# A change to a kernel

A Trainium2 kernel in raw Bass. Each change is traced through the code before it is run; then its result is given, and at the end why.

## The inputs

From the reference program:

~~~python
kernel_name = 'mk_gnn_preln_d4_gnn_r8_5c6352'
~~~

The reference program's inputs, by name, type and shape:

~~~text
x: float32 [3750, 256]
src: int32 [63750]
dst: int32 [63750]
edge_attr_64: float32 [63750, 64]
edge_type_8: int32 [63750]
L0_gnn_conv_weights: float32 [8, 4, 256, 64]
L0_gnn_attn_l: float32 [8, 4, 64]
L0_gnn_attn_r: float32 [8, 4, 64]
L0_gnn_h_bias: float32 [256]
L1_gnn_W: float32 [256, 10]
L1_gnn_bias: float32 [10]
L1_gnn_cluster_emb: float32 [10, 256]
L2_gnn_eps: float32 []
L2_gnn_ee_w1: float32 [64, 256]
L2_gnn_ee_b1: float32 [256]
L2_gnn_ee_w2: float32 [256, 256]
L2_gnn_ee_b2: float32 [256]
L2_gnn_w1: float32 [256, 1024]
L2_gnn_b1: float32 [1024]
L2_gnn_g1: float32 [1024]
L2_gnn_be1: float32 [1024]
L2_gnn_w2: float32 [1024, 1024]
L2_gnn_b2: float32 [1024]
L2_gnn_g2: float32 [1024]
L2_gnn_be2: float32 [1024]
L2_gnn_w3: float32 [1024, 256]
L2_gnn_b3: float32 [256]
L2_gnn_bn_g: float32 [256]
L2_gnn_bn_b: float32 [256]
L3_gnn_gamma: float32 [256]
L3_gnn_beta: float32 [256]
L3_gnn_W_l: float32 [256, 256]
L3_gnn_b_l: float32 [256]
L3_gnn_W_r: float32 [256, 256]
~~~

## The kernel

This version passes the check below. Parts that the changes do not touch are left out, as marked.

~~~python
from contextlib import ExitStack
import concourse.bass as bass
from concourse import mybir
P = 128
F32 = mybir.dt.float32
BF16 = mybir.dt.bfloat16
I32 = mybir.dt.int32
ALU = mybir.AluOpType
ACT = mybir.ActivationFunctionType
AX = mybir.AxisListType.X
DVE = mybir.EngineType.DVE
PE = mybir.EngineType.PE
# ... lines 13 to 26 left out
def gnn(nc, x, src, dst, edge_attr, edge_type, conv_w, attn_l, attn_r, h_bias, gcn_w, gcn_b, cluster,
        eps, ee_w1, ee_b1, ee_w2, ee_b2, w1, b1, g1, be1, w2, b2, g2, be2, w3, b3, bn_g, bn_b,
        gamma, beta, w_l, b_l, w_r, out):
    N, D = x.shape
    E = src.shape[0]
    R, H, _, DH = conv_w.shape
    RH = R * H
    K = gcn_w.shape[1]
    HID = w1.shape[1]
    ED = edge_attr.shape[1]
    KH = HID // P
    NT = -(-N // P)
    NJ = NT // 2
    NTAIL = N - (NT - 1) * P
    NPAD = NT * P
    LB, LT = 4, 125
    T = LB * LT
# ... lines 44 to 47 left out
    AW = NPAD + 40
    assert D == 2 * P and R * D == 2048 and NT % 2 == 0 and AW >= N + P and T * P >= E and EFULL == T - 2
    RW = D + H
    NB = 20
    NS = T // NB
# ... lines 53 to 59 left out
    NE = T // 4
# ... lines 61 to 64 left out
    with ExitStack() as ctx:
# ... lines 66 to 69 left out
        PS = ctx.enter_context(nc.psum_tensor("PS", [P, 8, 512], F32))
        X = sb("X", [P, NT, D])
        SUMS = sb("SUMS", [P, 5, AW])
        SL = sb("SL", [P, 10, D])
        OHB = sb("OHB", [P, 1280])
        AL = sb("AL", [P, 2048])
        BG = sb("BG", [P, 15872])
        DREL = sb("DREL", [P, T + 5])
# ... lines 78 to 82 left out
        IOTA = sb("IOTA", [P, P])
        IOTP = sb("IOTP", [P, 2])
        EPSC = sb("EPSC", [P, 1])
        W1A = sb("W1A", [ED + 1, D])
        EW2 = sb("EW2", [P, 2, D])
        GW = sb("GW", [P, 2, K])
        CE = sb("CE", [K, D])
        CW = sb("CW", [P, K])
        GB = sb("GB", [P, K])
        STAT = sb("STAT", [P, 2, 12])
        XST = sb("XST", [P, NT, 6])
        MV = sb("MV", [P, NT, 2])
        RS = sb("RS", [P, NT])
        NBI = sb("NBI", [P, NT])
        DG = sb("DG", [P, NT])
        COL = sb("COL", [P, 16])
        COL8 = sb("COL8", [P, 4, KH])
        SM = sb("SM", [P, 2, 8])
# ... lines 101 to 104 left out
        ACC, HS = SUMS[:, 0:3, :], SUMS[:, 3:5, :]
        AG = SUMS[:, 1:3, :]
        DEG = SUMS[:, 0, :]
        B2C, B1C, CSUM, CB2, SC2 = COL[:, 0:2], COL[:, 2:4], COL[:, 4:6], COL[:, 6:8], COL[:, 8:9]
        ACF = ACC.rearrange("p a n -> p (a n)")
        HSF = HS.rearrange("p a n -> p (a n)")
# ... lines 111 to 122 left out
        TM = HSF[:, 0:T * R].rearrange("p (t r) -> p t r", r=R)
        OHT = HSF[:, 4000:5280].bitcast(BF16).rearrange("p (h q e) -> p h q e", h=2, q=2)
        ELS = HSF[:, 6560:6560 + NT * RH].rearrange("p (t r) -> p t r", r=RH)
        CONT = SLF[0:HB_, 0:1614].bitcast(BF16)[:, 0:NS * (P + 1)].rearrange("p (b e) -> p b e", b=NS)
        HB = SLF[:, 1664:1664 + D]
        EXT = SLF[:, 1920:1920 + 2 * NB * (H + 1)].rearrange("p (i k c) -> p i k c", i=2, k=NB)
        SEL = SLF[0:HB_, 2120:2504].rearrange("p (c n) -> p c n", c=3)
        ET = HSF[:, 0:HB_]
        FS, MX, GX = (HSF[0:HB_, 128 + P * i:256 + P * i] for i in range(3))
# ... lines 132 to 140 stand in the diff
        SAME = HSF[:, 5000:5128].bitcast(BF16).rearrange("p (i n) -> p i n", i=2)
        BROW = OHB[0:1, 320:320 + T]
        RING = BG[:, 0:3 * NB * RW].rearrange("p (i k n) -> p i k n", i=3, k=NB)
        HT = BG[:, 0:2 * NPAD].rearrange("p (c n) -> p c n", c=2)
        SA = BG[:, 2 * NPAD:15872]
        RB = SA[:, 6144:6784].bitcast(BF16).rearrange("p (h e) -> p h e", h=2)
        QR = SA[0:1, 6784:6784 + T].bitcast(I32)
        TMP = OHB[:, 0:10 * RH].rearrange("p (h n) -> p h n", h=2)
        ER = SA[:, 2048:2048 + NT * RH]
        ERB = SA[:, 3200:3200 + (NT + 1) * 3 * RH // 2].bitcast(BF16)
# ... lines 151 to 156 stand in the diff
        EAT = [BG[0:ED + 1, 14336 + 512 * i:14848 + 512 * i].rearrange("p (k n) -> p k n", k=4) for i in range(2)]
        HM = [AL[:, 1024 * i:1024 * i + 1024].rearrange("p (k n) -> p k n", k=4) for i in range(2)]
        FIRST = BG[0:LT, 3584:3584 + LB * NPAD // 2].bitcast(BF16).rearrange("p (b n) -> p b n", b=LB)
        OWN, OWNR = (BG[0:LT, 11264 + LB * K * i:11264 + LB * K * (i + 1)].rearrange("p (b k) -> p b k", b=LB)
                     for i in range(2))
        OWN3 = BG[0:LT, 11344:11344 + LB * K3 // 2].bitcast(BF16).rearrange("p (b a k) -> p b a k", b=LB, a=3)
        TILE0 = BG[0:LT, 11404:11404 + NT]
        ZOWN = BG[:, 11464:11464 + NT * K].rearrange("p (t k) -> p t k", k=K)
        YS = BG[:, 12300:12300 + NT * K3 // 2].bitcast(BF16).rearrange("p (t a k) -> p t a k", a=3, k=K)
        Y = BG[:, 12800:12800 + NT * K].rearrange("p (t k) -> p t k", k=K)
# ... lines 167 to 198 left out
        S = {}
        def s(name):
            if name not in S:
                S[name] = sem(name)
            return S[name]
        AGG_BANKS = [0, 1, 3, 7]
        a_set = [sem(f"a_set{k}") for k in range(4)]
        rows_in = [sem(f"rows_in{k}") for k in range(3)]
        PE_MARKS = {n: i + 1 for i, n in enumerate((
# ... lines 208 to 214 stand in the diff
        PS_FIRST, PS_LAST = (PS[0:1, 4, i * H * (NB + 1):(i + 1) * H * (NB + 1)] for i in range(2))
# ... lines 216 to 221 stand in the diff
            n = adj(p, g, t)
            eng.wait_ge(s(f"a_in{n % NR}"), 16 * (n // NR + 1))
            return AR[p][n % NR]
# ... lines 225 to 227 left out
        def pairs(eng, step=None, per=0):
# ... lines 229 to 240 left out
        def ring(t):
            return SL[:, t % 10, :]
        def bc(ap, shape):
            return ap.broadcast_to(shape)
# ... lines 245 to 248 left out
        def _(sp):
            def load(dst_ap, src_ap, name):
                sp.dma_start(dst_ap, src_ap).then_inc(s(name), 16)
            def row(ap, n):
                return ap.partition_broadcast(n)
            sp.wait_ge(s("edge_pads"), 4)
# ... lines 255 to 268 left out
            sp.wait_ge(s("x_tail_zero"), 1)
# ... lines 270 to 289 left out
            sp.wait_ge(s("dve_mark"), DVE_MARKS["relq_ready"])
            load(rel_d.rearrange("(b t e) -> t b e", b=LB, e=P), RELQ.rearrange("t (b e) -> t b e", b=LB), "rel_out")
            sp.wait_ge(s("n0_tp"), NT)
            load(HB, row(h_bias, P), "hb_in")
            sp.wait_ge(s("rel_out"), 16)
            with sp.Fori(0, IT) as u:
                for h in range(2):
                    sp.wait_ge(s("oht_ready"), 2 * u + h + 1)
                    load(RB[:, h, :], rel_d[bass.ds((10 * u + 5 * h) * P, 5 * P)].partition_broadcast(P), f"rb_in{h}")
            sp.wait_ge(s("zero_ready"), 1)
# ... lines 300 to 306 stand in the diff
                n = min(4, EFULL - 4 * v)
                load(EA[v % 3][:, 0:n, :], edge_attr[4 * v * P:(4 * v + n) * P, :].rearrange("(k p) f -> p k f", p=P),
                     f"ea_in{v % 3}")
                if n < 4:
                    load(EA[v % 3][0:ETAIL, n, :], edge_attr[EFULL * P:E, :], f"ea_in{v % 3}")
            def adjacency(p, g, t):
                n, (c0, w) = adj(p, g, t), GROUPS[g]
                if n >= NR:
                    sp.wait_ge(s("a_used"), n - NR + 1)
# ... lines 316 to 322 left out
            for k in range(4):
                sp.wait_ge(a_set[k], 16 * len(range(k, TR, 4)))
            sp.wait_ge(s("dve_mark"), DVE_MARKS["y_ready"])
            adjacency_from(0, 0, every)
            adjacency_from(1, 0, NR)
            sp.wait_ge(s("a_used"), every)
            load(W1S, w1.rearrange("(c p) n -> p c n", p=P), "mlp_in")
            for q in range(NT // 5):
                adjacency_from(1, max(NR, 5 * q - 5), 5 * q)
                sp.wait_ge(s("n2_hr"), 5 * q + 5)
# ... lines 333 to 346 left out
            for c, used in ((5, 24), (6, 26), (7, 29)):
                sp.wait_ge(s("a_used"), 2 * every - NT + used)
                w2_rows(c)
            sp.wait_ge(s("a_used"), 2 * every)
            sp.wait_ge(s("mlp_in"), 16)
            load(W3S, w3.rearrange("(c p) n -> p c n", p=P), "mlp_in")
            for i in range(2):
                sp.wait_ge(s(f"h2_out{i}"), 16 * 3)
            for j in pairs(sp):
                for i in range(2):
                    sp.wait_ge(s(f"h2r_free{i}"), j + 1)
# ... lines 358 to 363 left out
            for i in range(2):
                sp.wait_ge(s(f"m_y{i}"), NJ)
            adjacency_from(2, 3, every)
            for q in range(NT // 5):
                sp.wait_ge(s("o_ready"), 5 * q + 5)
# ... lines 369 to 371 left out
            sp.wait_ge(s("out"), 16 * (NT // 5 + 1))
            for i in range(2):
                sp.wait_ge(s(f"stage_out{i}"), 16 * NJ)
        @block.gpsimd
        def _(pool):
# ... lines 377 to 384 left out
            def gather_feat(table):
                for t in range(T):
                    if t >= 3 * NB:
                        pool.wait_ge(s("agg_ps"), t - 3 * NB + 1 + 20)
# ... lines 389 to 392 left out
            pool.wait_ge(s("n0_tp"), NT)
# ... lines 394 to 401 left out
            pool.wait_ge(s("dve_mark"), DVE_MARKS["er_all"])
# ... lines 403 to 408 left out
            pool.wait_ge(s("a_zero"), 16 * NT)
            for t in range(TR):
                if t % MOST == 0:
# ... lines 412 to 421 stand in the diff
                ).then_inc(a_set[t % 4], 16)
            pool.wait_ge(s("l3_d"), 7 * (NJ - 1) + 1)
            pool.memset(SG, 0.0).then_inc(s("acc_zero"), 1)
        @block.scalar
        def _(act):
            step = Steps(act, s("act_steps"))
            def rstd(l):
                act.wait_ge(s("norm_stats"), l + 1)
                act.activation(RS[:, :], MV[:, :, 1], ACT.Sqrt, bias=EPSC[:, 0:1]).then_inc(s("norm_sqrt"), 1)
                act.wait_ge(s("norm_scale"), l + 1)
# ... lines 432 to 444 stand in the diff
            for t in range(NT):
                i = t % 2
                if t >= 2:
                    act.wait_ge(s(f"stage_out{i}"), 16 * (t // 2))
                act.activation(STAGE[:, i, :, D:RW], ELS[:, t, :].rearrange("p (r h) -> p r h", r=R),
                               ACT.Copy).then_inc(s("tab_el"), 1)
                for q in range(4):
                    act.wait_ge(s("tab_ps"), 4 * t + q + 1)
                    act.activation(STAGE[:, i, 2 * q:2 * q + 2, 0:D], PS[:, 4 + q, :].rearrange("p (r n) -> p r n", r=2),
                                   ACT.Copy).then_inc(s("tab_free"), 1)
# ... lines 455 to 460 left out
            act.activation(ACF, bc(EPSC[:, 0:1], [P, 3 * AW]), ACT.Copy, scale=0.0).then_inc(s("acc_zero"), 1)
# ... lines 462 to 464 left out
            def soft_take(b):
                act.wait_ge(s("ex_ps"), b + 1)
                act.activation(EXT[:, b % 2, :, 1:H + 1].rearrange("p k h -> p h k"),
                               PS_EX.rearrange("p (h k) -> p h k", h=H), ACT.Copy).then_inc(s("ex_sb"), 1)
# ... lines 469 to 471 left out
            for b in range(NS):
                act.wait_ge(s("ex_sb"), b + 1)
                for k in range(NB):
                    if b + 1 < NS and k == 13:
                        soft_exp(b + 1)
                    for q in range(H):
                        v = RING[:, b % 3, k, q * DH:(q + 1) * DH]
                        last = act.activation(v, v, ACT.Copy, scale=EXT[:, b % 2, k, 1 + q:2 + q])
# ... lines 480 to 497 stand in the diff
                if v >= 2 and q == 0:
# ... lines 499 to 505 stand in the diff
                for q in range(2):
# ... lines 507 to 512 stand in the diff
            for q in range(-(-NT // 4)):
                n = min(4, NT - 4 * q)
                act.wait_ge(s("g1_tp"), q + 1)
                act.activation(STRS[q // 5][:, (q % 5) * 4 * P:((q % 5) * 4 + n) * P], PS[0:K, q % 4, 0:n * P],
                               ACT.Copy).then_inc(s("g1_st"), 1)
            def split_cast(out, in_, name, n):
                act.wait_ge(s(name), n)
                act.activation(out, in_, ACT.Copy).then_inc(s("split"), 1)
# ... lines 521 to 534 left out
            def hidden_norm(i, j, l):
                n = 2 * j + l + 1
                act.wait_ge(s(f"m_var{i}"), n)
                act.activation(SM[:, i, 2:3], SM[:, i, 1:2], ACT.Sqrt, bias=EPSC[:, 0:1]).then_inc(s(f"m_sqrt{i}"), 1)
                act.wait_ge(s(f"m_scale{i}"), n)
                act.activation(ZR[:, i, :], ZR[:, i, :], ACT.Identity, scale=SM[:, i, 3:4],
                               bias=SM[:, i, 4:5]).then_inc(s(f"m_z{i}"), 1)
            def out_root(i, j):
                act.wait_ge(s(f"y_var{i}"), j + 1)
                act.activation(YM[:, i, 2:3], YM[:, i, 1:2], ACT.Sqrt, bias=EPSC[:, 0:1]).then_inc(s(f"y_sqrt{i}"), 1)
# ... lines 545 to 550 left out
            def rows_root(p, l):
                act.wait_ge(s("l3_d"), 7 * p + 2 * l + 1)
                act.activation(RS[:, 2 * l:2 * l + 2], MV[:, 2 * l:2 * l + 2, 1], ACT.Sqrt,
                               bias=EPSC[:, 0:1]).then_inc(s("l3_a"), 1)
# ... lines 555 to 560 left out
            def rows_second(p):
                act.wait_ge(s("l3_d"), 7 * p + 4)
                for i in range(2):
                    last = act.activation(HR[:, i, :], HR[:, i, :], ACT.Identity, scale=RS[:, 2 + i:3 + i],
                                          bias=NBI[:, 2 + i:3 + i])
                last.then_inc(s("l3_a"), 1)
            def rows_part(p, a):
                act.wait_ge(s("l3_d"), 7 * p + 5 + a)
                act.activation(PART[a][:, bass.ds(2 * p * D, 2 * D)], HR[:, :, :].rearrange("p i n -> p (i n)"),
                               ACT.Copy).then_inc(s("l3_a"), 1)
# ... lines 571 to 601 left out
            act.wait_ge(s("pe_mark"), PE_MARKS["w3_ps"])
            for w in range(2):
                act.activation(WLR[:, w, :, :].rearrange("p c n -> p (c n)"), PS[:, 6 + w, :], ACT.Copy).then_inc(s("w3_sb"), 1)
# ... lines 605 to 607 left out
            def self_columns(t):
# ... lines 609 to 611 left out
                act.activation(HTR[:, t % 2, :, :].rearrange("p c n -> p (c n)"), PS[:, t % 2, 0:D],
                               ACT.Copy).then_inc(s("n3_ht"), 1)
# ... lines 614 to 616 left out
        def _(pe):
            def turn(out_ap, in_ap, k):
                return pe.transpose(out_ap, in_ap, IDENT[0:k, 0:k])
            pe.sem_inc(s("agg_ps"), 20)
            pe.wait_ge(s("const_ready"), 3)
            pe.wait_ge(s("dve_mark"), DVE_MARKS["prep_ready"])
# ... lines 623 to 633 left out
            def turn_ring(l, t):
                pe.wait_ge(s(f"n{l}_hr"), t + 1)
                if t >= 4:
                    pe.wait_ge(s(f"n{l}_ht"), t - 3)
                bank = t % 4 + (4 if l == 2 else 0)
                turn(PS[:, bank, 0:P], ring(t)[:, 0:P], P)
                turn(PS[:, bank, P:D], ring(t)[:, P:D], P).then_inc(s(f"n{l}_tp"), 1)
            pe.wait_ge(s("dve_mark"), DVE_MARKS["aw_ready"])
# ... lines 642 to 655 left out
            last.then_inc(s("pe_mark"), 1)
# ... lines 657 to 672 left out
            pe.wait_ge(s("dve_mark"), DVE_MARKS["er_parts"])
# ... lines 674 to 685 left out
            pe.wait_ge(s("dve_mark"), DVE_MARKS["base_row"])
            pe.matmul(PS[:, 3, 0:T], ONES[0:1, :], BROW, start=True, stop=True).then_inc(s("pe_mark"), 1)
            def soft_turn(b):
                pe.wait_ge(s("e_in"), b + 1)
                turn(PS_E, ET, P).then_inc(s("e_ps"), 1)
            def soft_ends(b):
# ... lines 692 to 697 left out
            def soft_carry(b):
# ... lines 699 to 702 left out
            def soft_back(b):
# ... lines 704 to 710 left out
            def gat_sum(b, k):
                n = NB * b + k
                bank = AGG_BANKS[n % 4]
                if k == 0:
                    pe.wait_ge(s("ex_sb"), b + 1)
                pe.wait_ge(s("msg_ready"), n + 1)
                if k % 5 == 0:
                    pe.wait_ge(s("oh_ready"), n // 5 + 1)
                pe.wait_ge(s("added"), n + 7)
                pe.matmul(PS[0:H + 1, bank, 0:P], EXT[:, b % 2, k, :], OH[:, k % 10, :], start=True, stop=True)
                for c in range(2):
                    last = pe.matmul(PS[:, bank, (c + 1) * P:(c + 2) * P], RING[:, b % 3, k, c * P:(c + 1) * P],
                                     OH[:, k % 10, :], start=True, stop=True)
                turn(PS[:, bank, 3 * P:4 * P], bc(KEY[:, n:n + 1], [P, P]), P).then_inc(s("agg_ps"), 1)
            pe.wait_ge(s("sel_ready"), 1)
# ... lines 726 to 743 stand in the diff
                if v >= 1:
                    pe.wait_ge(s("hid_ready"), 2 * v + q - 1)
                for k in range(2):
                    last = pe.matmul(PS[:, 4 + q, k * D:(k + 1) * D], EAT[v % 2][:, 2 * q + k, :], W1A[:, :],
                                     start=True, stop=True)
                last.then_inc(s("hid_ps"), 1)
            def hidden_sum(v, k):
                n = 4 * v + k
                if k == 0:
                    pe.wait_ge(s("oh_ready"), T // 5 + 2 + v)
                if k % 2 == 0:
                    pe.wait_ge(s("hid_ready"), 2 * v + k // 2 + 1)
                pe.wait_ge(s("added"), T + n + 7)
                for c in range(2):
                    last = pe.matmul(PS[:, AGG_BANKS[k], c * P:(c + 1) * P], HM[v % 2][:, k, c * P:(c + 1) * P],
                                     OH[:, 4 * (v % 2) + k, :], start=True, stop=True)
                last.then_inc(s("agg_ps"), 1)
            def adjacent(p, g, t, lhs):
# ... lines 762 to 765 left out
                for part in range(3):
                    for c in range(2):
                        for o in range(0, w, 512):
                            m = min(512, w - o)
                            last = pe.matmul(PS[:, 4 * (g % 2) + 2 * c + o // 512, 0:m], lhs(t, part)[:, c * P:(c + 1) * P],
# ... lines 771 to 822 stand in the diff
            turned = 0
            for g, (c0, w) in enumerate(GROUPS):
# ... lines 825 to 830 stand in the diff
                for t in range(NT):
                    rhs = adjacency_here(pe, 0, g, t)
# ... lines 833 to 837 left out
                if g == 2:
                    pe.wait_ge(s("dve_mark"), DVE_MARKS["own_ready"])
# ... lines 840 to 849 left out
            last.then_inc(s("pe_mark"), 1)
            NQ = -(-NT // 4)
            pe.wait_ge(s("dve_mark"), DVE_MARKS["z_soft"])
# ... lines 853 to 902 left out
            def dense3(i, j):
                pe.wait_ge(s(f"m_h{i}"), 2 * j + 2)
                pe.wait_ge(s("mlp_in"), 32)
                dense(i, H1T, W3S, [0], D, 4 + 2 * i).then_inc(s(f"m_y{i}"), 1)
# ... lines 907 to 946 left out
            last.then_inc(s("pe_mark"), 1)
# ... lines 948 to 995 left out
        def _(dve):
            step = Steps(dve, s("dve_steps"))
            tt, ts, stt, cp = dve.tensor_tensor, dve.tensor_scalar, dve.scalar_tensor_tensor, dve.tensor_copy
            for t, v in ((DI, int(PAD_DST)), (SI, 0), (TI, 0)):
                dve.memset(t, v).then_inc(s("edge_pads"), 1)
            dve.memset(D80[:, NS - 1, :], int(PAD_DST)).then_inc(s("edge_pads"), 1)
            dve.memset(X[:, NT - 1, :], 0.0).then_inc(s("x_tail_zero"), 1)
# ... lines 1003 to 1016 left out
            tt(v3(RELQ), v3(DF), bc(QC[:, 1, :].unsqueeze(2), [LT, LB, P]), ALU.subtract).then_inc(s("dve_mark"), 1)
            dve.engine_nop().then_inc(s("dve_mark"), 1)
            dve.wait_ge(s("prep_t"), 1)
            dve.wait_ge(s("const_ready"), 3)
            cp(IDXST[:, :], PS[:, 2, 0:T]).then_inc(s("idx_ready"), 1)
            cp(IDXS[:, :], PS[:, 1, 0:T]).then_inc(s("idx_ready"), 1)
# ... lines 1023 to 1039 left out
            def row_stats(of=X, ready=None):
                for t in range(NT):
                    if ready:
                        dve.wait_ge(s(ready), t + 1)
                    last = dve.bn_stats(XST[:, t, :], of[:, t, :])
                step(last)
                row_means()
            def row_means():
                for t in range(NT):
                    last = dve.bn_aggr(MV[:, t, :], XST[:, t, :])
# ... lines 1050 to 1055 stand in the diff
                    .then_inc(s("norm_scale"), 1)
            dve.wait_ge(s("x_in"), 32)
            row_stats()
            norm_scale(0)
# ... lines 1060 to 1068 left out
            cp(CSR, bc(CSUM.unsqueeze(2), [P, 2, P])).then_inc(s("dve_mark"), 1)
            def take_turned(l, t):
                dve.wait_ge(s(f"n{l}_tp"), t + 1)
                cp(HT[:, :, t * P:(t + 1) * P], PS[:, t % 4, 0:D].rearrange("p (c n) -> p c n", c=2))\
                    .then_inc(s(f"n{l}_ht"), 1)
# ... lines 1074 to 1076 left out
            for q in range(4):
# ... lines 1078 to 1080 left out
                cp(ELS[:, 8 * q:8 * q + n, :], v[:, :, 0, :]).then_inc(s("elr_done"), 1)
# ... lines 1082 to 1084 left out
            dve.wait_ge(s("pe_mark"), PE_MARKS["cw_ps"])
            cp(CW[:, :], PS[:, 6, 0:K]).then_inc(s("tab_free"), 4)
# ... lines 1087 to 1093 left out
            dve.engine_nop().then_inc(s("dve_mark"), 1)
            dve.sem_inc(s("oht_ready"), 2)
            dve.sem_inc(s("er_done"), 2)
# ... lines 1097 to 1122 left out
            dve.engine_nop().then_inc(s("dve_mark"), 1)
            dve.wait_ge(s("dst_in"), 16 * 3 * H)
            step(dve.memset(CONT, 0.0))
            step(tt(CONT[:, :, 1:P], D80[:, :, 1:P], D80[:, :, 0:P - 1], ALU.is_equal))
            ts(CONT, CONT, BIG, -BIG, ALU.mult, ALU.add).then_inc(s("cont_ready"), 1)
            dve.wait_ge(s("cont_ready"), 1)
            dve.wait_ge(s("hb_in"), 16)
            cp(BROW, BASE[:, :]).then_inc(s("dve_mark"), 1)
            step(stt(out=KEY, in0=IDXS[:, :], scalar=4096.0, in1=DREL[:, 0:T], op0=ALU.mult, op1=ALU.add))
            step(tt(X[:, :, :], X[:, :, :], bc(HB.unsqueeze(1), [P, NT, D]), ALU.add))
            dve.wait_ge(s("pe_mark"), PE_MARKS["base_ps"])
# ... lines 1134 to 1144 left out
            cp(PS_IOTA, IOTA[:, :]).then_inc(s("dve_mark"), 1)
            dve.wait_ge(s("dve_mark"), DVE_MARKS["gat_start"])
            h3 = lambda a: a.rearrange("o (h k) -> o h k", h=H)
            def soft_in(b):
# ... lines 1149 to 1151 left out
                stt(out=ET, in0=ET, scalar=0.2, in1=ET, op0=ALU.mult, op1=ALU.max).then_inc(s("e_in"), 1)
# ... lines 1153 to 1177 left out
                step(tt(ARG[:, P:P + 1], PS_CARRY[:, 0:1], MX[:, 0:1], ALU.subtract))
                tt(ARG[:, 0:P], PS_E, MX, ALU.subtract).then_inc(s("e_shift"), 1)
            def gat_one_hot(n):
# ... lines 1181 to 1186 stand in the diff
            dve.wait_ge(s("acc_zero"), 1)
            dve.sem_inc(s("added"), 10)
            SOFT_DVE = {0: soft_in, 3: soft_local, 6: soft_rows, 9: soft_shift}
            for b in range(NS):
# ... lines 1191 to 1193 left out
                for k in range(NB):
# ... lines 1195 to 1197 left out
                    if b > 0 and k == 0:
                        dve.wait_ge(s("ex_ps"), b + 1)
                        dve.wait_ge(s("added"), n + 10)
                        c = SUMS[:, 0:3, bass.ds(base[0], 1)]
                        step(tt(c, c, PS_RESC.unsqueeze(2), ALU.mult))
                        if n == MOST:
                            cp(VAL[:, 0:MOST], MULT[:, 0:MOST]).then_inc(s("dve_mark"), 1)
                    if b + 1 < NS and k in SOFT_DVE:
                        SOFT_DVE[k](b + 1)
                    dve.wait_ge(s("agg_ps"), n + 21)
                    a = SUMS[:, 0:3, bass.ds(base[k], P)]
                    add = tt(a, a, PS[:, AGG_BANKS[n % 4], 0:3 * P].rearrange("p (a n) -> p a n", a=3), ALU.add)
                    add._wait_ge(s("added"), n + 10)
                    ts(SAME[:, n % 2, :], PS[:, AGG_BANKS[n % 4], 3 * P:4 * P], KEY[:, n:n + 1], 0.0, ALU.is_equal, ALU.add,
# ... lines 1212 to 1223 stand in the diff
                    skip_runtime_bounds_check_because="clamped to N when it was computed")
                return base
            def first_one_hot(b, q):
# ... lines 1227 to 1242 stand in the diff
                        a = HS[:, :, bass.ds(base[n % 20], P)]
# ... lines 1244 to 1249 stand in the diff
                    dve.wait_ge(s("a_used"), adj(0, g, NT - 1) + 1)
                    v = PS[0:K3, 2 * (g % 2):2 * (g % 2) + 2, :].rearrange("p a n -> p (a n)")
                    if g == 0:
                        step(cp(VBK, v[:, 0:512]))
                    o = 512 if g == 0 else 0
                    cp(ACC[0:K3, 1, c0 + o - 512:c0 + w - 512], v[:, o:w]).then_inc(s("d_free"), 1)
                    if g == 1:
                        dve.wait_ge(s("pe_mark"), PE_MARKS["own_tp"])
# ... lines 1258 to 1263 left out
                        dve.engine_nop().then_inc(s("dve_mark"), 1)
            def neighbours(p, into, held, banks, ahead=None, beside=None):
                for g, (c0, w) in enumerate(GROUPS):
# ... lines 1267 to 1275 left out
                    dve.engine_nop().then_inc(s("d_free"), 1)
# ... lines 1277 to 1280 left out
                            base = bases(n, 10)
                        a = into[:, :, bass.ds(base[n % 10], 1)]
                        step(tt(a, a, held[:, :, n:n + 1], ALU.add))
# ... lines 1284 to 1327 stand in the diff
                if a < 2:
                    step(tt(Z, Y if a == 0 else Z, YS[:, :, a, :], ALU.subtract))
            dve.engine_nop().then_inc(s("ys_ready"), 1)
            cluster_sums()
            dve.wait_ge(s("pe_mark"), PE_MARKS["f1_tp"])
# ... lines 1333 to 1342 left out
            tt(Z, Z, bc(ZM.unsqueeze(2), [P, NT, K]), ALU.subtract).then_inc(s("dve_mark"), 1)
# ... lines 1344 to 1346 left out
            tt(Z, Z, bc(ZM.unsqueeze(2), [P, NT, K]), ALU.mult).then_inc(s("dve_mark"), 1)
            for t in range(NT + 1):
                if t < NT:
                    dve.wait_ge(s("g1_mm"), t + 1)
                    tt(X[:, t, :], X[:, t, :], PS[:, 4 + t % 4, 0:D], ALU.add).then_inc(s("g1_done"), 1)
# ... lines 1352 to 1380 left out
            for i in range(2):
                dve.sem_inc(s(f"m_out{i}"), 1)
                dve.sem_inc(s(f"h2r_free{i}"), 1)
# ... lines 1384 to 1442 left out
            def rows_affine(p):
# ... lines 1444 to 1446 left out
                ts(HR, HR, 0.0, None, ALU.max).then_inc(s("l3_d"), 1)
            def rows_rest(p, a):
                dve.wait_ge(s("l3_a"), 7 * p + 5 + a)
                h = HR[:, :, :].rearrange("p i n -> p (i n)")
                tt(h, h, PART[a][:, bass.ds(2 * p * D, 2 * D)], ALU.subtract).then_inc(s("l3_d"), 1)
# ... lines 1452 to 1491 left out
            def self_add(t):
                dve.wait_ge(s("n3_ps"), t + 1)
                tt(X[:, t, :], X[:, t, :], PS[:, 2 + t % 2, 0:D], ALU.add).then_inc(s("n3_done"), 1)
            def mean_of(q):
                v = slice(5 * q * P, 5 * (q + 1) * P)
                tt(SG[:, :, v], SG[:, :, v], bc(SUMS[:, 0:1, v], [P, 2, 5 * P]), ALU.mult).then_inc(s("o_mean"), 1)
# ... lines 1498 to 1530 left out
~~~

## The check

Each version is built for the chip and then run in the instruction-level simulator with its race detector on. The run must end, and the outputs must be finite and agree with the reference within bounds. A version can fail by a data race, a semaphore race, a deadlock, NaN or inf, wrong values, a read of memory that it has not written, or a refusal by the build. The simulator fills memory that was never written with NaN and refuses most reads of bytes that still belong to an earlier tile.

## Change 1, to the kernel above

~~~diff
--- before.py
+++ after.py
@@ -132,9 +132,17 @@
         ARG, EXS = HSF[0:HB_, 512:513 + P], HSF[0:HB_, 704:705 + P]
         SFR, SBR, KF4, KB4 = (HSF[0:1, 896 + 128 * i:896 + 128 * i + H * (NB + 1)] for i in range(4))
         CFB = HSF[0:1, 1408:1408 + 2 * HB_].rearrange("o (i n) -> o i n", i=2)
-        RDN = HSF[:, 1600:1600 + NT * H].rearrange("p (t h) -> p t h", h=H)
+        RDN = OHB[:, 1024:1024 + NT * H].rearrange("p (t h) -> p t h", h=H)
         MOST = 20 * NB
         BESIDE_GAT = 2 * NB
+        LAST = T - NB
+        SUM_V = lambda t: 3 + 2 * t
+        STATS_V = SUM_V(NT)
+        SCALE_V = STATS_V + 3
+        NORM_V = lambda t: SCALE_V + 3 + t
+        FIRST_V = lambda i: 4 + 2 * i
+        FIRST_SUMS = 1024
+        EARLY = 25
         KEY, MULT = HSF[:, 1760:1760 + T], HSF[:, 2260:2260 + T]
         ZRO = HSF[:, 2816:2816 + AD // 4].bitcast(BF16)
         TCOL = HSF[:, 4000:4000 + T]
@@ -151,6 +159,8 @@
         AW_ = SA[:, 3072:3200].rearrange("p (c n) -> p c n", c=2)
         JR, WR, KR, LR = (BG[0:1, 512 * i:512 * i + T + 1] for i in range(4))
         HTR = BG[:, 15360:15872].rearrange("p (i c n) -> p i c n", i=2, c=2)
+        HT1 = BG[:, 0:(2 + NT - EARLY) * D].rearrange("p (i c n) -> p i c n", i=2 + NT - EARLY, c=2)
+        HT1_AT = lambda t: t % 2 if t < EARLY else 2 + t - EARLY
         CSR = AL[:, D:2 * D].rearrange("p (c n) -> p c n", c=2)
         OH = OHB[:, :].rearrange("p (k n) -> p k n", k=10)
         EA = [BG[:, 13568 + 256 * i:13824 + 256 * i].rearrange("p (k n) -> p k n", k=4) for i in range(3)]
@@ -208,7 +218,7 @@
             "cw_ps", "base_ps", "f0_den", "n1_ps", "cb2_ps", "own_tp", "f1_tp", "w3_ps"))}
         DVE_MARKS = {n: i + 1 for i, n in enumerate((
             "relq_ready", "prep_ready", "aw_ready", "er_parts", "er_all", "base_row",
-            "gat_start", "adj_most", "adj_ready", "dg_in", "y_ready", "edge_start", "own_ready", "z_shift",
+            "gat_start", "adj_most", "edge_start", "adj_ready", "dg_in", "y_ready", "own_ready", "z_shift",
             "z_soft"))}
         PS_E = PS[0:HB_, 2, 0:P]
         PS_IOTA = PS[:, 2, P:2 * P]
@@ -216,6 +226,10 @@
         PS_CARRY = PS[0:HB_, 5, 0:2]
         PS_EX = PS[:, 6, 0:HB_]
         PS_RESC = PS[:, 6, 128:131]
+        EDGE_TURN = PS[0:ED, 6, :]
+        PS_DEN, PS_ROW1 = PS[:, 2, 0:NT * (H + 1)], PS[:, 2, 0:D]
+        PS_LOGIT = [PS[:, 2, D:D + EARLY * K], PS[:, 2, 0:(NT - EARLY) * K]]
+        PS_CB2 = PS[:, 2, D + EARLY * K:D + EARLY * K + 2]
         def adj(p, g, t):
             return (p * len(GROUPS) + g) * NT + t
         def adjacency_here(eng, p, g, t):
@@ -300,7 +314,7 @@
             for t in range(NT):
                 sp.wait_ge(s("agg_ps"), 20 + 15 * t)
                 load(rows(a_d, t).rearrange("p (a n) -> p a n", a=2), bc(ZRO.unsqueeze(1), [P, 2, AD // 2]), "a_zero")
-            sp.wait_ge(s("f0_done"), NT)
+            sp.wait_ge(s("agg_ps"), 20 + LAST)
             for v in range(NE):
                 if v >= 3:
                     sp.wait_ge(s("ea_used"), v - 2)
@@ -412,10 +426,8 @@
                     pool.wait_ge(s("dve_mark"), DVE_MARKS["adj_ready" if t else "adj_most"])
                 if t < BESIDE_GAT:
                     pool.wait_ge(s("agg_ps"), 20 + T - BESIDE_GAT + t)
-                elif t < BESIDE_GAT + 2 * NT:
-                    pool.wait_ge(s("f0_done"), 1 + (t - BESIDE_GAT) // 2)
                 else:
-                    pool.wait_ge(s("agg_ps"), 20 + T + t - BESIDE_GAT - 2 * NT)
+                    pool.wait_ge(s("agg_ps"), 20 + T + t - BESIDE_GAT)
                 pool.indirect_dma_start(
                     a_d.rearrange("n (w o) -> (n w) o", o=1), bass.IndirectOffsetOnAxis(ap=IDXS[:, t:t + 1], axis=0),
                     VAL[:, t:t + 1], None,
@@ -432,13 +444,11 @@
             def norm_row(l, t):
                 act.activation(ring(t), X[:, t, :], ACT.Relu, scale=RS[:, t:t + 1],
                                bias=NBI[:, t:t + 1]).then_inc(s(f"n{l}_hr"), 1)
-            def norm_ring(l):
-                rstd(l)
-                for t in range(NT):
-                    if t >= 10:
-                        act.wait_ge(s(("n0_tp", "n1_used")[l]), t - 9)
-                    norm_row(l, t)
-            norm_ring(0)
+            rstd(0)
+            for t in range(NT):
+                if t >= 10:
+                    act.wait_ge(s("n0_tp"), t - 9)
+                norm_row(0, t)
             act.wait_ge(s("small_in"), 16 * 15)
             act.activation(B1C, B1C, ACT.Relu).then_inc(s("b1_relu"), 1)
             act.wait_ge(s("elr_done"), 2 * 4)
@@ -480,18 +490,11 @@
                     last.then_inc(s("msg_ready"), 1)
                     if b + 1 < NS and k == 18:
                         soft_take(b + 1)
-            for c in range(8):
-                act.wait_ge(s("deg_ps"), c + 1)
-                n = min(512, AW - 512 * c)
-                act.activation(DEG[:, 512 * c:512 * c + n], PS[:, 4 + c % 4, 0:n], ACT.Copy).then_inc(s("deg_sb"), 1)
-            act.wait_ge(s("dve_mark"), DVE_MARKS["dg_in"])
-            act.activation(DG[:, :], DG[:, :], ACT.Sqrt, bias=1.0).then_inc(s("dg_sqrt"), 1)
-            norm_ring(1)
             def edge_turned(v):
                 act.wait_ge(s("ea_used"), v + 1)
                 if v >= 2:
                     act.wait_ge(s("hid_ps"), 2 * (v - 1))
-                act.activation(EAT[v % 2][0:ED, :, :], PS[0:ED, 2 + 4 * (v % 2), :].rearrange("p (k n) -> p k n", k=4),
+                act.activation(EAT[v % 2][0:ED, :, :], EDGE_TURN.rearrange("p (k n) -> p k n", k=4),
                                ACT.Copy).then_inc(s("ea_t"), 1)
             def edge_relu(v, q):
                 act.wait_ge(s("hid_ps"), 2 * v + q + 1)
@@ -499,7 +502,6 @@
                     act.wait_ge(s("agg_ps"), 20 + T + 4 * (v - 1))
                 act.activation(HM[v % 2][:, 2 * q:2 * q + 2, :], PS[:, 4 + q, :].rearrange("p (k n) -> p k n", k=2),
                                ACT.Relu).then_inc(s("hid_ready"), 1)
-            act.wait_ge(s("dve_mark"), DVE_MARKS["edge_start"])
             edge_turned(0)
             edge_turned(1)
             for v in range(NE):
@@ -507,6 +509,28 @@
                     edge_relu(v, q)
                 if v + 2 < NE:
                     edge_turned(v + 2)
+                if v == 0:
+                    act.wait_ge(s("dve_mark"), DVE_MARKS["adj_ready"])
+                    act.wait_ge(s("a_zero"), 16 * NT)
+                    act.activation(HS[:, :, FIRST_SUMS:AW], bc(EPSC[:, 0:1].unsqueeze(1), [P, 2, AW - FIRST_SUMS]),
+                                   ACT.Copy, scale=0.0).then_inc(s("hs_zero"), 1)
+                if v == 5:
+                    act.wait_ge(s("dve_mark"), DVE_MARKS["dg_in"])
+                    act.activation(DG[:, :], DG[:, :], ACT.Sqrt, bias=1.0).then_inc(s("dg_sqrt"), 1)
+                if v == SCALE_V:
+                    act.wait_ge(s("norm_stats"), 2)
+                    act.activation(RS[:, :], MV[:, :, 1], ACT.Sqrt, bias=EPSC[:, 0:1]).then_inc(s("norm_sqrt"), 1)
+                t = v - NORM_V(0)
+                if 0 <= t < NT:
+                    if t == 0:
+                        act.wait_ge(s("norm_scale"), 2)
+                    if t >= 10:
+                        act.wait_ge(s("n1_used"), t - 9)
+                    norm_row(1, t)
+            for c in range(8):
+                act.wait_ge(s("deg_ps"), c + 1)
+                n = min(512, AW - 512 * c)
+                act.activation(DEG[:, 512 * c:512 * c + n], PS[:, 4 + c % 4, 0:n], ACT.Copy).then_inc(s("deg_sb"), 1)
             act.wait_ge(s("dve_mark"), DVE_MARKS["z_shift"])
             act.activation(Z, Z, ACT.Exp).then_inc(s("z_exp"), 1)
             act.wait_ge(s("dve_mark"), DVE_MARKS["z_soft"])
@@ -726,18 +750,12 @@
             for part in (soft_turn, soft_ends, soft_carry, soft_back):
                 part(0)
             pe.wait_ge(s("dve_mark"), DVE_MARKS["gat_start"])
-            SOFT_PE = {2: soft_turn, 5: soft_ends, 8: soft_carry, 15: soft_back}
-            for b in range(NS):
-                for k in range(NB):
-                    if b + 1 < NS and k in SOFT_PE:
-                        SOFT_PE[k](b + 1)
-                    gat_sum(b, k)
             def net_turn(v):
                 pe.wait_ge(s(f"ea_in{v % 3}"), 16 * (v // 3 + 1) + (16 if v == NE - 1 else 0))
-                if v >= 2:
-                    pe.wait_ge(s("ea_t"), v - 1)
+                if v >= 1:
+                    pe.wait_ge(s("ea_t"), v)
                 for k in range(4):
-                    last = turn(PS[0:ED, 2 + 4 * (v % 2), k * P:(k + 1) * P], EA[v % 3][:, k, :], P)
+                    last = turn(EDGE_TURN[:, k * P:(k + 1) * P], EA[v % 3][:, k, :], P)
                 last.then_inc(s("ea_used"), 1)
             def hidden(v, q):
                 pe.wait_ge(s("ea_t"), v + 1)
@@ -771,52 +789,79 @@
                                              rhs[:, o:o + m], start=(t == 0 and part == 0),
                                              stop=(t == NT - 1 and part == 2))
                 last.then_inc(s("a_used"), 1)
-            pe.wait_ge(s("added"), T + 10)
-            for t in range(NT):
-                last = turn(PS[:, 2, (H + 1) * t:(H + 1) * (t + 1)], SUMS[0:H + 1, 0, t * P:(t + 1) * P], H + 1)
-            last.then_inc(s("pe_mark"), 1)
+            SOFT_PE = {2: soft_turn, 5: soft_ends, 8: soft_carry, 15: soft_back}
+            for b in range(NS):
+                for k in range(NB):
+                    if b + 1 < NS and k in SOFT_PE:
+                        SOFT_PE[k](b + 1)
+                    gat_sum(b, k)
+                    if b == NS - 1 and k == 11:
+                        net_turn(0)
+                    if b == NS - 1 and k == 15:
+                        net_turn(1)
+                    if b == NS - 1 and k in (16, 18):
+                        pe.wait_ge(s("dve_mark"), DVE_MARKS["edge_start"])
+                        hidden(0, (k - 16) // 2)
+            def weight_sums():
+                pe.wait_ge(s("added"), T + 10)
+                for t in range(NT):
+                    last = turn(PS_DEN[:, (H + 1) * t:(H + 1) * (t + 1)], SUMS[0:H + 1, 0, t * P:(t + 1) * P], H + 1)
+                last.then_inc(s("pe_mark"), 1)
+            def sums_turn(t):
+                if t == 0:
+                    pe.wait_ge(s("dve_mark"), DVE_MARKS["dg_in"])
+                else:
+                    pe.wait_ge(s("f0_done"), t)
+                for c in range(2):
+                    last = turn(PS_ROW1[:, c * P:(c + 1) * P], SUMS[:, c + 1, t * P:(t + 1) * P], P)
+                last.then_inc(s("f0_tp"), 1)
+            def row_turn(t):
+                pe.wait_ge(s("n1_hr"), t + 1)
+                if t >= 1:
+                    pe.wait_ge(s("n1_ht"), t)
+                for c in range(2):
+                    last = turn(PS_ROW1[:, c * P:(c + 1) * P], ring(t)[:, c * P:(c + 1) * P], P)
+                last.then_inc(s("n1_tp"), 1)
+            def row_logits(t):
+                pe.wait_ge(s("n1_ht"), t + 1)
+                for c in range(2):
+                    last = pe.matmul(PS_LOGIT[t // EARLY][:, t % EARLY * K:(t % EARLY + 1) * K], HT1[:, HT1_AT(t), c, :], GW[:, c, :],
+                                     start=(c == 0), stop=(c == 1))
+                last.then_inc(s("n1_mm"), 1)
+            for v in range(NE):
+                for k in range(4):
+                    hidden_sum(v, k)
+                    if k == 1 and v + 2 < NE:
+                        net_turn(v + 2)
+                    if k % 2 == 0 and v + 1 < NE:
+                        hidden(v + 1, k // 2)
+                if v == 0:
+                    weight_sums()
+                for t in range(NT):
+                    if v == SUM_V(t):
+                        sums_turn(t)
+                    if v == NORM_V(t) + 1 and t < EARLY:
+                        row_logits(t)
+                    if v == NORM_V(t):
+                        row_turn(t)
+                if v == NORM_V(NT):
+                    for t in range(EARLY, NT):
+                        row_logits(t)
+                    pe.wait_ge(s("n1_mm"), NT)
+                    pe.sem_inc(s("pe_mark"), 1)
+                    pe.wait_ge(s("b1_relu"), 1)
+                    for f in range(2):
+                        for c in range(2):
+                            last = pe.matmul(PS_CB2[:, f:f + 1], EW2[:, c, f * P:(f + 1) * P], B1C[:, c:c + 1],
+                                             start=(c == 0), stop=(c == 1))
+                    last.then_inc(s("pe_mark"), 1)
+            pe.wait_ge(s("added"), 2 * T + 10)
             for c in range(8):
                 if c >= 4:
                     pe.wait_ge(s("deg_sb"), c - 3)
                 n = min(512, AW - 512 * c)
                 pe.matmul(PS[:, 4 + c % 4, 0:n], ONES[0:1, :], SUMS[0:1, 0, 512 * c:512 * c + n],
                           start=True, stop=True).then_inc(s("deg_ps"), 1)
-            for t in range(NT):
-                if t >= 2:
-                    pe.wait_ge(s("f0_done"), t - 1)
-                for c in range(2):
-                    last = turn(PS[:, t % 2, c * P:(c + 1) * P], SUMS[:, c + 1, t * P:(t + 1) * P], P)
-                last.then_inc(s("f0_tp"), 1)
-            pe.wait_ge(s("deg_sb"), 8)
-            for t in range(NT + 2):
-                if t < NT:
-                    turn_ring(1, t)
-                if t >= 2:
-                    v = t - 2
-                    pe.wait_ge(s("n1_ht"), v + 1)
-                    for c in range(2):
-                        last = pe.matmul(PS[:, 4, v * K:(v + 1) * K], HT[:, c, v * P:(v + 1) * P], GW[:, c, :],
-                                         start=(c == 0), stop=(c == 1))
-            last.then_inc(s("pe_mark"), 1)
-            pe.wait_ge(s("b1_relu"), 1)
-            for f in range(2):
-                for c in range(2):
-                    last = pe.matmul(PS[:, 6, f:f + 1], EW2[:, c, f * P:(f + 1) * P], B1C[:, c:c + 1],
-                                     start=(c == 0), stop=(c == 1))
-            last.then_inc(s("pe_mark"), 1)
-            pe.wait_ge(s("dve_mark"), DVE_MARKS["edge_start"])
-            net_turn(0)
-            net_turn(1)
-            for q in range(2):
-                hidden(0, q)
-            for v in range(NE):
-                for k in range(4):
-                    hidden_sum(v, k)
-                    if k == 0 and v + 2 < NE:
-                        net_turn(v + 2)
-                    if k % 2 == 1 and v + 1 < NE:
-                        hidden(v + 1, k // 2)
-            pe.wait_ge(s("added"), 2 * T + 10)
             def cluster_turn(t):
                 return turn(PS[:, 4 + t // 15, t % 15 * K3:(t % 15 + 1) * K3], ACC[0:K3, 1, t * P:(t + 1) * P], K3)
             pe.wait_ge(s("ys_ready"), 1)
@@ -825,6 +870,7 @@
                 if g >= 2:
                     pe.wait_ge(s("d_free"), g - 1)
                 if g == 2:
+                    pe.wait_ge(s("deg_sb"), 8)
                     for b in range(LB):
                         last = turn(PS[0:LT, 7, b * K3:(b + 1) * K3], VBK[:, b * LT:(b + 1) * LT], K3)
                     last.then_inc(s("pe_mark"), 1)
@@ -1050,6 +1096,8 @@
                 step(last)
             def norm_scale(l):
                 dve.engine_nop().then_inc(s("norm_stats"), 1)
+                norm_scaled(l)
+            def norm_scaled(l):
                 dve.wait_ge(s("norm_sqrt"), l + 1)
                 step(dve.reciprocal(RS[:, :], RS[:, :]))
                 stt(out=NBI[:, :], in0=MV[:, :, 0], scalar=-1.0, in1=RS[:, :], op0=ALU.mult, op1=ALU.mult)\
@@ -1181,6 +1229,10 @@
                 k = slice(5 * (n % 2), 5 * (n % 2) + 5)
                 mine(dve, tt(OH[:, k, :], bc(PS_IOTA.unsqueeze(1), [P, 5, P]),
                              bc(DREL[:, 5 * n:5 * n + 5].unsqueeze(2), [P, 5, P]), ALU.is_equal), "oh_ready", n + 1)
+            def edge_one_hot(v):
+                k = slice(4 * (v % 2), 4 * (v % 2) + 4)
+                tt(OH[:, k, :], bc(IOTA[:, :].unsqueeze(1), [P, 4, P]),
+                   bc(DREL[:, 4 * v:4 * v + 4].unsqueeze(2), [P, 4, P]), ALU.is_equal).then_inc(s("oh_ready"), 1)
             gat_one_hot(0)
             for part in (soft_in, soft_local, soft_rows, soft_shift):
                 part(0)
@@ -1212,12 +1264,15 @@
                        accum_out=MULT[:, n:n + 1]).then_inc(s("added"), 1)
                     if k % 10 == 6 and n // 5 + 1 < T // 5:
                         gat_one_hot(n // 5 + 1)
-            dve.sem_inc(s("oh_ready"), 1)
+                    if n == LAST + 5:
+                        for i in range(2):
+                            step(dve.memset(EAT[i][ED:ED + 1, :, :], 1.0))
+                        step(ts(TILE0, IOTA[0:LT, 0:NT], -float(P), None, ALU.mult))
+                        dve.sem_inc(s("dve_mark"), 1)
+                    if n == LAST + 16:
+                        dve.sem_inc(s("oh_ready"), 1)
+                        edge_one_hot(0)
             dve.wait_ge(s("added"), T + 10)
-            def edge_one_hot(v):
-                k = slice(4 * (v % 2), 4 * (v % 2) + 4)
-                tt(OH[:, k, :], bc(IOTA[:, :].unsqueeze(1), [P, 4, P]),
-                   bc(DREL[:, 4 * v:4 * v + 4].unsqueeze(2), [P, 4, P]), ALU.is_equal).then_inc(s("oh_ready"), 1)
             def bases(first, n):
                 _, base = nc.values_load_multi_w_load_instructions(
                     BASE[:, first:first + n], engines=[DVE], min_val=0, max_val=N,
@@ -1227,16 +1282,48 @@
                 stt(out=FIRST[:, b, 5 * q * P:5 * (q + 1) * P].rearrange("p (t n) -> p t n", t=5),
                     in0=bc(IOTA[0:LT, :].unsqueeze(1), [LT, 5, P]), scalar=QC[:, 0, b:b + 1],
                     in1=bc(TILE0[:, 5 * q:5 * q + 5].unsqueeze(2), [LT, 5, P]), op0=ALU.subtract, op1=ALU.is_equal)
+            def attention_weights():
+                dve.wait_ge(s("pe_mark"), PE_MARKS["f0_den"])
+                den = PS_DEN.rearrange("p (t c) -> p t c", t=NT)
+                step(ts(RDN, den[:, :, 1:H + 1], 1e-30, None, ALU.max))
+                cp(DG[:, :], den[:, :, 0]).then_inc(s("dve_mark"), 1)
+                step(dve.reciprocal(RDN, RDN))
+            def attention_out(t):
+                dve.wait_ge(s("f0_tp"), t + 1)
+                for h in range(H):
+                    o = slice(h * DH, (h + 1) * DH)
+                    last = stt(out=X[:, t, o], in0=PS_ROW1[:, o], scalar=RDN[:, t, h:h + 1], in1=X[:, t, o],
+                               op0=ALU.mult, op1=ALU.add)
+                last.then_inc(s("f0_done"), 1)
+            def attention_stats(t):
+                dve.wait_ge(s("f0_done"), t + 1)
+                return dve.bn_stats(XST[:, t, :], X[:, t, :])
+            def row_logits_in(t):
+                dve.wait_ge(s("n1_tp"), t + 1)
+                if t >= 2:
+                    dve.wait_ge(s("n1_mm"), min(t - 1, EARLY))
+                cp(HT1[:, HT1_AT(t), :, :], PS_ROW1.rearrange("p (c n) -> p c n", c=2)).then_inc(s("n1_ht"), 1)
+                tt(X[:, t, :], X[:, t, :], ring(t), ALU.add).then_inc(s("n1_used"), 1)
+            def logits_out():
+                dve.wait_ge(s("pe_mark"), PE_MARKS["cb2_ps"])
+                for i, (t0, t1) in enumerate(((0, EARLY), (EARLY, NT))):
+                    step(tt(Y[:, t0:t1, :], PS_LOGIT[i].rearrange("p (t k) -> p t k", k=K),
+                            bc(CW[:, :].unsqueeze(1), [P, t1 - t0, K]), ALU.add))
+                tt(Y, Y, bc(DG[:, :].unsqueeze(2), [P, NT, K]), ALU.mult).then_inc(s("dve_mark"), 1)
+                dve.wait_ge(s("dve_mark"), DVE_MARKS["y_ready"])
+                step(tt(CB2, PS_CB2, B2C, ALU.add))
+                step(ts(SC2, SC2, 2.0, None, ALU.add))
             def edge_adds():
-                step(ts(TILE0, IOTA[0:LT, 0:NT], -float(P), None, ALU.mult))
-                edge_one_hot(0)
                 for v in range(NE):
                     if v % 5 == 0:
                         base = bases(4 * v, 20)
                     if v + 1 < NE:
                         edge_one_hot(v + 1)
-                    if 20 <= v < 20 + 6 * LB:
-                        first_one_hot((v - 20) // 6, (v - 20) % 6)
+                    for i in range(6 * LB):
+                        if v == FIRST_V(i):
+                            first_one_hot(i // 6, i % 6)
+                    if v == 1:
+                        dve.wait_ge(s("hs_zero"), 1)
                     for k in range(4):
                         n = 4 * v + k
                         dve.wait_ge(s("agg_ps"), T + n + 21)
@@ -1244,6 +1331,26 @@
                         add = tt(a, a, PS[:, AGG_BANKS[k], 0:D].rearrange("p (a n) -> p a n", a=2), ALU.add)
                         add._wait_ge(s("added"), T + n + 10)
                         add.then_inc(s("added"), 1)
+                    if v == 1:
+                        attention_weights()
+                    for t in range(NT + 1):
+                        if v == SUM_V(t):
+                            if t < NT:
+                                attention_out(t)
+                            if t >= 1:
+                                last = attention_stats(t - 1)
+                    if v == STATS_V:
+                        step(last)
+                        row_means()
+                        dve.wait_ge(s("dg_sqrt"), 1)
+                        step(dve.reciprocal(DG[:, :], DG[:, :]))
+                        dve.engine_nop().then_inc(s("norm_stats"), 1)
+                    if v == SCALE_V:
+                        norm_scaled(1)
+                    if 0 <= v - NORM_V(0) < NT:
+                        row_logits_in(v - NORM_V(0))
+                    if v == NORM_V(NT):
+                        logits_out()
                 dve.wait_ge(s("added"), 2 * T + 10)
             def cluster_sums():
                 for g, (c0, w) in enumerate(GROUPS):
@@ -1284,44 +1391,9 @@
             def sum_banks(g):
                 return PS[:, 4 * (g % 2):4 * (g % 2) + 4, :].rearrange("p (c a) n -> p c (a n)", c=2)
             cp(VAL[:, MOST:T], MULT[:, MOST:T]).then_inc(s("dve_mark"), 1)
-            dve.wait_ge(s("pe_mark"), PE_MARKS["f0_den"])
-            den = PS[:, 2, 0:NT * (H + 1)].rearrange("p (t c) -> p t c", t=NT)
-            cp(DG[:, :], den[:, :, 0]).then_inc(s("dve_mark"), 1)
-            step(ts(RDN, den[:, :, 1:H + 1], 1e-30, None, ALU.max))
-            step(dve.reciprocal(RDN, RDN))
-            for t in range(NT + 1):
-                if t < NT:
-                    dve.wait_ge(s("f0_tp"), t + 1)
-                    for h in range(H):
-                        o = slice(h * DH, (h + 1) * DH)
-                        last = stt(out=X[:, t, o], in0=PS[:, t % 2, o], scalar=RDN[:, t, h:h + 1], in1=X[:, t, o],
-                                   op0=ALU.mult, op1=ALU.add)
-                    last.then_inc(s("f0_done"), 1)
-                if t >= 1:
-                    dve.wait_ge(s("f0_done"), t)
-                    last = dve.bn_stats(XST[:, t - 1, :], X[:, t - 1, :])
-            step(last)
-            row_means()
-            dve.wait_ge(s("dg_sqrt"), 1)
-            step(dve.reciprocal(DG[:, :], DG[:, :]))
-            norm_scale(1)
-            for t in range(NT):
-                take_turned(1, t)
-                tt(X[:, t, :], X[:, t, :], ring(t), ALU.add).then_inc(s("n1_used"), 1)
-            dve.wait_ge(s("n1_used"), NT)
-            dve.wait_ge(s("pe_mark"), PE_MARKS["n1_ps"])
-            step(tt(Y, PS[:, 4, 0:NT * K].rearrange("p (t k) -> p t k", k=K), bc(CW[:, :].unsqueeze(1), [P, NT, K]),
-                    ALU.add))
-            tt(Y, Y, bc(DG[:, :].unsqueeze(2), [P, NT, K]), ALU.mult).then_inc(s("dve_mark"), 1)
-            dve.wait_ge(s("dve_mark"), DVE_MARKS["y_ready"])
+            dve.wait_ge(s("dve_mark"), DVE_MARKS["adj_ready"])
             dve.wait_ge(s("a_zero"), 16 * NT)
-            step(dve.memset(HS, 0.0))
-            for i in range(2):
-                step(dve.memset(EAT[i][ED:ED + 1, :, :], 1.0))
-            dve.wait_ge(s("pe_mark"), PE_MARKS["cb2_ps"])
-            step(tt(CB2, PS[:, 6, 0:2], B2C, ALU.add))
-            step(ts(SC2, SC2, 2.0, None, ALU.add))
-            dve.sem_inc(s("dve_mark"), 1)
+            step(dve.memset(HS[:, :, 0:FIRST_SUMS], 0.0))
             edge_adds()
             for a in range(3):
                 step(cp(YS[:, :, a, :], Y if a == 0 else Z))
~~~

### Trace

1. Hunks in order.
- RDN moves to OHB[1024:]; step constants (LAST, SUM_V, STATS_V, SCALE_V, NORM_V, FIRST_V, EARLY) are added.
- HT1 is laid over BG from 0.
- `edge_start` becomes mark 9, before `adj_ready`.
- EDGE_TURN takes bank 6; PS_DEN, PS_ROW1, PS_LOGIT and PS_CB2 take bank 2.
- SP edge loads wait `agg_ps` instead of `f0_done`; the Pool scatter thresholds change likewise.
- ScalarE: the second norm goes inside the edge loop, part of HS is zeroed there, and the degree copies go after it.
- PE: edge work starts in the last GAT batch; turns and logits go inside the edge loop; degree matmuls follow; `deg_sb` 8 is waited at g == 2.
- DVE: norm_scaled is split off, edge_one_hot(0) is early, the attention and logit stages go inside edge_adds, and the HS memset shrinks.

2. Sizes. 3584 + 4·NPAD/2 = 11264 gives NPAD = 3840, NT = 30, AW = 3880. K = 10 (11264 + 80 = 11344), H = 2 (PS_RESC has 3 columns), R = 8, RW = 258, NE = 125. SUM_V(29) = 61, STATS_V = 63, SCALE_V = 66, NORM_V(0) = 69, NORM_V(29) = 98, NORM_V(30) = 99.

3. RDN: columns 1024:1084 are in OH slot 8. Edge one-hots use slots 0..7. RDN is first written at v = 1, after all GAT sums. Disjoint.

4. Does the early edge input overwrite a live RING slot? Each slot is 20·258 = 5160 columns. Batch 24 uses slot 0 (0:5160); batch 23 uses slot 2 (10320:15480), which holds TILE0, EA and EAT. SP waits `agg_ps` 500, so sums 0..479 are done. DVE's memset at n = 485 follows `agg_ps` 506. FIRST (3584:11264) is first written at v = 4, after GAT. Closed.

5. Bank 6 holds PS_EX and PS_RESC during GAT. net_turn(0) comes after gat_sum at n = 491, which waits `added` 498: adds through 487 are done, so the DVE rescale at n = 480 is past. PE waited `ex_sb` 25 at k == 0, which covers the ScalarE read. Each later turn v waits `ea_t` ≥ v, the single buffer's read. Closed. hidden(0, q) writes banks 4 and 5, whose soft users for batch 24 ran during batch 23.

6. Does the early start deadlock? PE at k = 15 needs `ea_t` 1; ScalarE gives it after its message loop, which has no printed wait on PE k ≥ 15. At k = 16 PE needs `edge_start`, given at n = 485. ScalarE v = 0 needs `ea_used` 3, from net_turn(2) at PE v = 0, k = 1, which needs `ea_t` 2, already given by edge_turned(1). `adj_ready` comes from DVE before edge_adds. No cycle.

7. `oh_ready`: 100 GAT counts, then sem_inc to 101 and edge_one_hot(0) to 102. At n = 496 `agg_ps` 517 has arrived, and PE at n = 495 consumed 100. Slots 0..3 were last read at n = 493. Marks count 8 (n = 400), 9 (n = 485), 10, 11, 12 in issue order. Closed.

8. HS zeroing. DVE clears 0:1024 of each row, ScalarE 1024:3880. ScalarE waits `adj_ready`, behind the MULT read, and `a_zero` 480, behind the ZRO reads. DVE waits `hs_zero` at v = 1. The v = 0 adds land at bases of the first four tiles; 128-wide windows over dst imply sorted edges, so these are small. No fault shown.

9. Degree block: PE waits `added` 1010 before banks 4..7; `deg_sb` 8 precedes VBK's turn in bank 7. Groups 0 and 1 write banks 0..3 meanwhile. The printed lines leave no conflict.

10. Attention turns share bank 2: sums_turn(0) waits `dg_in`, behind both PS_DEN reads (the `ts` is stepped, the `cp` increments); sums_turn(t) waits `f0_done` ≥ t. Sound for t = 1, 15, 29.

11. Row turns and logits, t < 25. At v = 70 PE runs row_logits(0), which waits `n1_ht` 1, then row_turn(1). At v = 94: row_logits(24) waits `n1_ht` 25, then row_turn(25). A logit matmul always follows the copy of the latest turn. HT1 slot reuse waits `n1_mm` ≥ t - 1. Closed for these.

12. Late ones. PS_LOGIT[1] is `PS[:, 2, 0:50]`, inside PS_ROW1 = `PS[:, 2, 0:256]`. At v = 98 PE issues row_turn(29). At v = 99 it issues row_logits(25), whose only wait is `pe.wait_ge(s("n1_ht"), t + 1)`, so 26. It writes columns 0:10. DVE's copy of turn 29 raises `n1_ht` to 30. row_turn(29) itself waited just 29, the copy of turn 28. Does another PE wait cover the copy of 29?

13. Candidates before row_logits(25):
- hidden_sum(99, 3), n = 399, waits `added` ≥ T + 406. With the initial 10, that is edge adds 0..395. Add 395 is v = 98, k = 3. DVE issues row_logits_in(29) after that add and before add 396. Not covered.
- `oh_ready` 201 is edge_one_hot(99), issued by DVE at the start of v = 98. Not covered.
- hidden(100, 1) waits `hid_ready` 200 from ScalarE edge_relu(99, 1), which needs `hid_ps` and `agg_ps`. ScalarE norm_row(1, 29) waits `n1_used` 20. Neither follows the copy.
- net_turn(101) waits `ea_t` 101 and its load: ScalarE and SP only.
Nothing orders the DVE read of columns 0:256 for t = 29 before the PE write of 0:10, and both are in bank 2 on the same quadrants. The Trainium skill's PSUM page says two engines on one bank and quadrant collide, even at different columns, and must be semaphore-guarded by bank. row_logits(26) to (28) wait 27 to 29 and are equally open; only row_logits(29) waits 30. `pe.wait_ge(s("n1_mm"), NT)` comes after the writes.

14. DVE's own wait at t = 29 is `n1_mm` ≥ min(28, 25) = 25, met at v = 94, so it does not reverse the order either. PE is released by add 395, just when DVE turns to that copy, so the overlap is close in time too.

15. Weighing: the start-up, HS, OH and degree moves have ordering lines. The uncovered pair is the copy of PS_ROW1 for t = 29 against row_logits(25..28). Wrong logits could follow, but the unordered bank 2 access is met first. The forecast is a data race in PSUM.

Verdict before the run: it fails with a data race (chance of passing: 9 in 100).

### Result

The version failed with a data race.

~~~text
PsumBankConflict: PSUM bank conflict (core 0): PE WRITE(PS) and the earlier DVE READ(PS) both use PSUM bank 2, partitions 0-31, and nothing orders them: the earlier instruction is DVE instruction #2894 and engine PE is only synchronized with DVE instructions through #2893.
Prior Instruction I-41540 : DVE TensorCopy wait:S[n1_mm]>=25 out=[dt.float32@BG_set+1536:[[15872, 128], [1, 256]]] in=[dt.float32@PS_set+1024:[[4096, 128], [1, 256]]]  update:S[n1_ht]++1
Current Instruction I-25157 :  PE Matmult wait:S[n1_ht]>=26 out=[dt.float32@PS_set+1024:[[4096, 128], [1, 10]]] in=[dt.float32@GW_set:[[20, 128], [1, 10]], dt.float32@BG_set+512:[[15872, 128], [1, 128]]] start_tensor_calc=True stop_tensor_calc=False tile_size=(128, 128) tile_position=(0, 0) 
~~~

## Trying a fix

Steps 12 and 13 found this fault. DVE instruction #2894 is the copy of `PS_ROW1`, columns 0:256, for row tile 29, with its `n1_mm` 25 wait. The PE write of columns 0:10 is `row_logits(25)` with `n1_ht` 26; PE knows DVE only through #2893.

~~~diff
--- before.py
+++ after.py
@@ -846,4 +846,5 @@
                         row_turn(t)
                 if v == NORM_V(NT):
+                    pe.wait_ge(s("n1_ht"), NT)
                     for t in range(EARLY, NT):
                         row_logits(t)
~~~

The `n1_ht` count of 30 puts all five late logit tiles behind the last read of `PS_ROW1`. No cycle arises: that copy needs `n1_tp` 30 and `n1_mm` 25, both supplied by PE before the new wait. The early tiles already follow the latest copy. The remaining risk lies after step 99, in the moved degree matmuls and the cluster phase, whose printed waits look sufficient but whose neighbours are partly left out. Chance of passing: 86 in 100.

The patched version passed the check.

The pass confirms that one wait on `n1_ht` 30 suffices under these inputs; the patched version was not run on a chip. It cures the fault: the missing edge from the last copy to the first late logits now exists. Only the overlap of `row_logits(25)` to `row_logits(28)` with that copy is given up, and no part of the change. `row_logits(29)` already waited for 30. The printed lines show no second place to mend.

## Why change 1 failed

The deciding rule is in the Trainium skill's PSUM page: accesses by two engines to one bank and quadrant must be ordered, and an overlap raises an error and corrupts reads. Before the change the turns used banks 0 to 3 and the logits bank 4, so a wait for the operand alone was enough. A chip would be exposed when the two accesses meet in time, and also when the write lands first, because `row_logits(25)` to `row_logits(28)` write columns 0:40, which the copy still has to read (not run).

The trace in hindsight. Steps 12 and 13 decided it, and their counts recount correctly.

Step 2 is false: "H = 2 (PS_RESC has 3 columns)". Those columns match the three planes of `SUMS[:, 0:3, ...]`, not H + 1. `EXT` starts at 1920 and holds 2·NB·(H + 1) columns; ending exactly at 2120, where `SEL` starts, it gives H = 4, so RW = 260.

Step 3's "1024:1084" is 1024:1144, still in slot 8. Step 4's "5160 columns" is 5200, with slot 0 at 0:5200 and slot 2 at 10400:15600 in place of "10320:15480". Both conclusions stand.

Step 8 rested on a guess about edge order ("first four tiles"). The simulator pass of the patched version leaves it standing only for these inputs.

To carry over. When a change moves writes into a PSUM bank and quadrant that another engine also reads or writes, whichever columns are used, check that each such pair of accesses is ordered. A wait for the count belonging to the write's own operand does not show that a read of the bank issued after the counted instruction has finished.
